# A change to a kernel

A Trainium2 kernel in raw Bass. Each change is traced through the code before it is run; then its result is given, and at the end why.

## The inputs

From the reference program:

~~~python
kernel_name = 'mk_cond_resid_d4_seqx_r4_4c448d'
~~~

The reference program's inputs, by name, type and shape:

~~~text
x: float32 [4, 512, 256]
itok_B_0_8: int32 [4]
itok_B_0_7: int32 [4]
itok_B_0_2: int32 [4]
L0_cond_W1: float32 [10, 256, 64]
L0_cond_b1: float32 [10, 64]
L0_cond_W2: float32 [10, 64, 256]
L0_cond_b2: float32 [10, 256]
L0_cond_gamma: float32 [10, 256]
L0_cond_beta: float32 [10, 256]
L1_cond_weight: float32 [8, 256, 256]
L1_cond_bias: float32 [8, 256]
L2_cond_expert_wi: float32 [4, 256, 1024]
L2_cond_expert_wo: float32 [4, 1024, 256]
L2_cond_share_wi: float32 [3, 256, 1024]
L2_cond_share_wo: float32 [3, 1024, 256]
L2_cond_gate_vecs: float32 [3, 4]
L2_cond_gate_w1: float32 [1024, 256]
L2_cond_gate_w2: float32 [256, 4]
L3_cond_W1: float32 [256, 64]
L3_cond_b1: float32 [64]
L3_cond_v: float32 [64]
~~~

## The kernel

This version passes the check below. Parts that the changes do not touch are left out, as marked.

~~~python
from contextlib import ExitStack
import concourse.bass as bass
from concourse import mybir
ALU = mybir.AluOpType
ACT = mybir.ActivationFunctionType
AX = mybir.AxisListType
F32 = mybir.dt.float32
F32R = mybir.dt.float32r
BF16 = mybir.dt.bfloat16
I32 = mybir.dt.int32
P = 128
NEG = -1e30
LN_EPS = 1e-5
GATE_TEMP = 0.1
class Steps:
    def __init__(self, sem, names, first=0):
        self.sem, self.names, self.first = sem, names.split(), first
    def at(self, i, name):
        return i * len(self.names) + (self.names.index(name) + 1 - self.first * len(self.names))
# ... lines 20 to 25 left out
):
    B, S, D = x.shape
    KD = D // P
    R = S // P
    A = L0_W1.shape[2]
    F = L2_share_wi.shape[2]
    CH = F // P
    NETS = 2 + L2_share_wi.shape[0]
    NG = NETS - 1
    SLOTS = NETS * CH
    PAIRS = SLOTS // 2
    RING = 4
# ... lines 38 to 41 left out
    NE = L2_gate_vecs.shape[1]
    assert 2 * A == P
    assert PAIRS % RING == 0 and HALVES % 2 == 0 and HP == 2
    A_SLOT = dict(xT=24, hid=26, subj_w=27, adapt=28, stats=29, xb=31, norm=30, normT=32, x1_hi=33, x1_lo=35, y=36, base=37)
# ... lines 46 to 48 left out
    HB = 3
    LAG = HB - 1
    NET_AT = (2, 0, 1, 3, 4)
    GROUP_AT = (0, 1, 1, 2, 3)
    GROUP_FIRST = (0, CH, 3 * CH, 4 * CH)
    GROUP_END = (CH, 3 * CH, 4 * CH, 5 * CH)
    GATE_OF = (1, 0, 2, 3)
    GROUP_BANKS = ((1, 0), (2, 0), (1, 0), (2, 0))
    LATE_TSUM = SLOTS - CH
# ... lines 58 to 64 stand in the diff
        def psum(name, shape):
            return ctx.enter_context(nc.psum_tensor(name, shape, F32))
        def sem(name):
            return ctx.enter_context(nc.semaphore(name))
        ident = sb("ident", [P, P])
        ones = sb("ones", [P, P])
        rel_sign = sb("rel_sign", [P, P], BF16)
        G = 32
# ... lines 73 to 100 left out
        x_rows = sb("x_rows", [P, R, D])
        w1 = sb("w1", [P, KD, A])
        w1_st = sb("w1_st", [P, KD, 2 * A], F32R)
        ONE_HI, ONE_LO = A, A + G
        w2 = sb("w2", [A, D])
        b2 = sb("b2", [ONE_HI + 1, D])
        w2_hi = sb("w2_hi", [2 * A, D], F32R)
        w2_lo = sb("w2_lo", [ONE_LO + 1, D], F32R)
# ... lines 109 to 112 left out
        subj_wT_hi = sb("subj_wT_hi", [P, KD, D], F32R)
        subj_wT_lo = sb("subj_wT_lo", [P, KD, D], F32R)
# ... lines 115 to 117 left out
        hT_hi = sb("hT_hi", [ONE_LO + 1, S], F32R)
        hT_both = sb("hT_both", [2 * A, S], F32R)
        norm = sb("norm", [P, R, D])
        stats = sb("stats", [P, R, 6])
        aggr = sb("aggr", [P, R, 2])
        neg_mean = sb("neg_mean", [P, R])
        neg_shift = sb("neg_shift", [P, R])
# ... lines 125 to 127 left out
        rstd = sb("rstd", [P, R])
# ... lines 129 to 135 left out
        raw_wo = sb("raw_wo", [P, 2, CH // 2, D])
        wi_hi = sb("wi_hi", [P, RING, KD, 2 * P], F32R)
        wi_lo = sb("wi_lo", [P, RING, KD, 2 * P], F32R)
        wo_hi = sb("wo_hi", [P, RING, 2, D], F32R)
# ... lines 140 to 153 left out
        score_col = sb("score_col", [P, R])
# ... lines 155 to 184 left out
        ps_hid = psum("ps_hid", [P, HB, S])
        ps_net = psum("ps_net", [P, 3, S])
# ... lines 187 to 190 left out
        w1_in, b1_in, b2_in, w2_in, beta_in, gamma_in = sem("w1_in"), sem("b1_in"), sem("b2_in"), sem("w2_in"), sem("beta_in"), sem("gamma_in")
        raw_in = [sem("raw_in0"), sem("raw_in1")]
        zeros_ready, const_ready, const_step, rel_ready, att_w_ready = (
            sem("zeros_ready"), sem("const_ready"), sem("const_step"), sem("rel_ready"), sem("att_w_ready"))
        par_step, par_exp_done, mix_ready = sem("par_step"), sem("par_exp_done"), sem("mix_ready")
        x2_hi_ready, x2_lo_ready = sem("x2_hi_ready"), sem("x2_lo_ready")
        w_hi_ready, w_lo_ready, end_wo_lo_ready = sem("w_hi_ready"), sem("w_lo_ready"), sem("end_wo_lo_ready")
        hid_done, hid_hi_ready, hid_lo_ready = sem("hid_done"), sem("hid_hi_ready"), sem("hid_lo_ready")
        net_chunk_done = sem("net_chunk_done")
        base_ready = sem("base_ready")
        evac_act = Steps(sem("evac_act"), "g0 g1 g2 g3")
        evac_dve = Steps(sem("evac_dve"), "g0 g1 g2 g3")
        a_pe = Steps(sem("a_pe"), "xT0 xT1 hid subj_wT adapt0 adapt1 normT0 normT1 y0 y1", 1)
        a_act = Steps(sem("a_act"), "xhi0 xhi1 hid_below hid_up subj_w_hi x1hi0 x1hi1", 1)
# ... lines 205 to 215 stand in the diff
        c_dve = Steps(sem("c_dve"), "gate_max gate_rec gates comb00 comb10 comb01 comb11 comb02 comb12 comb03 comb13 x3lo0 x3lo1 mask "
                                    "val_hi val_lo att_sum att_hi att_lo diag score_col prefix max1 suffix tops top below sel own bias max2 edge_hi edge_lo arg "
                                    "wgt_hi phi plo wgt_lo tsum_lo den0 rden0 out0 out1 den1 rden1 out2 out3")
        e_pe = Steps(sem("e_pe"), "gate_h logits rows0 att0 att1 score_row0 score_row1 rows1 score_col tsum out0 out1 out2 out3")
        e_act = Steps(sem("e_act"), "last0 gate_h gate_exp gated0 gated1 x3hi0 x3hi1 att0 att1 rows0 val_hi0 rows1 score_col val_hi1 "
                                    "late0 late1 edge wgt0 wgt_hi0 exp0 wgt1 wgt_hi1 tsum_hi exp1 late2 late3")
        e_dve = Steps(sem("e_dve"), "mask gate_max gate_rec gates comb0 comb1 comb2 comb3 mid last1 ones x3lo0 x3lo1 "
                                    "late_den0 late_rden0 prefix0 max10 prefix1 max11 suffix1 suffix0 tops top below sel own bias "
                                    "max20 edge_hi edge_lo arg0 max21 arg1 phi0 plo0 late_den1 late_rden1 tsum_lo phi1 plo1 "
                                    "den0 rden0 out0 out1 den1 rden1 out2 out3")
        e_pool = Steps(sem("e_pool"), "comb0 comb1 val_lo0 val_lo1 wgt_lo0 late0 late1 wgt_lo1 late2 late3")
        block = ctx.enter_context(nc.Block())
        def f32(ap):
            return ap.bitcast(F32)
# ... lines 230 to 263 left out
        def c_buffers(final):
            return (x_rows, values_in(wi_hi[:]), values_in(wi_lo[:])) if final else (x3_rows, val_hi, val_lo)
        def par_of(i):
            return par[:, i * NPAR:(i + 1) * NPAR]
        def expert_weight(b, net):
            return par[:, b * NPAR + net:b * NPAR + net + 1]
        def out_bank(t, mode):
            if mode == "late":
                return ps_net[:, (2, 1)[t % 2], 0:VW]
            if mode == "final" and t >= 2:
                return ps_hid[:, t - 2, 0:VW]
            return ps_side[:, t % 2, 0:VW]
        def side_by_side(weights):
            return weights[:, :, 0:A], weights[:, :, A:2 * A]
        def set_bias_row(v, dve, here, done):
            one = slice(ONE_HI, ONE_HI + 1)
            done(v.tensor_copy(w2_lo[one], b2[one]))
            here("b2_hi")
            done(v.tensor_tensor(w2_lo[ONE_LO:ONE_LO + 1], b2[one], f32(w2_lo[one]), ALU.subtract))
        @block.sync
        def _(sp):
            lang_row, subj_row, type_row = (a.rearrange("(o b) -> o b", o=1) for a in (lang_id, subj_id, type_id))
            def load_x(i):
                sp.dma_start(x_rows[:], x[bass.ds(i, 1)].rearrange("o (r p) d -> p (o r) d", p=P)).then_inc(x_in, 16)
            def load_params(i):
                lang = sp.value_load(lang_row[0:1, bass.ds(i, 1)], min_val=0, max_val=L0_W1.shape[0] - 1)
# ... lines 290 to 297 stand in the diff
                    subj = sp.value_load(subj_row[0:1, bass.ds(i, 1)], min_val=0, max_val=L1_weight.shape[0] - 1)
                    su = bass.ds(subj, 1)
                    if not (isinstance(i, int) and i == 0):
                        sp.dma_start(subj_w[:], L1_weight[su].rearrange("o (k p) d -> p (o k) d", p=P)).then_inc(subj_in, 16)
                    sp.dma_start(subj_b[:], L1_bias[su].rearrange("o (k p) -> p (o k)", p=P)).then_inc(subj_b_in, 16)
            def load_resident():
                sp.dma_start(type_bc_i[:], type_id.rearrange("(o b) -> o b", o=1).to_broadcast([P, B])).then_inc(types_in, 16)
                sp.dma_start(gate_vecs[:], L2_gate_vecs.rearrange("(o t) e -> o (t e)", o=1).to_broadcast([P, NT * NE])).then_inc(small_in, 16)
                with nc.allow_non_contiguous_dma(reason="two vectors, one element to a partition"):
                    sp.dma_start(att_b[:], L3_b1.rearrange("(a o) -> a o", o=1)).then_inc(small_in, 16)
                    for part in (slice(0, A), slice(A, P)):
                        sp.dma_start(att_v[part], L3_v.rearrange("(a o) -> a o", o=1)).then_inc(small_in, 16)
                sp.dma_start(att_w[:], L3_W1.rearrange("(k p) a -> p k a", p=P)).then_inc(small_in, 16)
                sp.dma_start(gate_w2[:], L2_gate_w2.rearrange("(k p) g -> p k g", p=P)).then_inc(gate_in, 16)
                sp.dma_start(gate_w1[:], L2_gate_w1.rearrange("(c p) d -> p c d", p=P)).then_inc(gate_in, 16)
            def load_half(b, h, kind):
                slot, net, part = h % 2, NET_AT[h // 2], h % 2
                if not (isinstance(b, int) and b == 0 and h < 2):
                    sp.wait_ge(w_lo_ready, b * PAIRS + HP * (h - 1))
# ... lines 317 to 322 left out
                sp.dma_start(raw_wi[:, slot], wi.rearrange("o (k p) f -> p (o k) f", p=P)).then_inc(raw_in[slot], 16)
                sp.dma_start(raw_wo[:, slot], wo.rearrange("o (c p) d -> p (o c) d", p=P)).then_inc(raw_in[slot], 16)
            def store(i, half, final=False):
                _, _, dve_s, n = c_steps(i, final)
                sp.wait_ge(dve_s.sem, dve_s.at(n, f"out{2 * half + 1}"))
# ... lines 328 to 332 left out
            def batch(b, first, last):
                kind = None
                for h in range(HALVES):
# ... lines 336 to 341 left out
                    if h == 4 and not last:
                        if first:
                            sp.wait_ge(x2_lo_ready, KD)
                        else:
                            sp.wait_ge(a_dve.sem, a_dve.at(b, "x2T1"))
# ... lines 347 to 356 left out
            for half in range(2):
                sp.wait_ge(e_pool.sem, e_pool.at(0, f"late{2 * half + 1}"))
                store_rows(LATE, half, norm)
                store(B - 1, half, True)
            sp.wait_ge(out_stored, 32 * B)
        @block.tensor
        def _(pe):
            mm = nc.tensor.matmul
# ... lines 365 to 382 left out
            def transpose_half(bank, src, h):
                for k in range(KD):
                    for r in range(R // 2):
                        c = k * HS + r * P
                        last = nc.tensor.transpose(bank[:, c:c + P], src[:, h * R // 2 + r, k * P:(k + 1) * P], ident[:])
                return last
            def transpose_subj(bank, with_identity=False):
                for k in range(KD):
                    for o in range(KD):
                        c = k * D + o * P
                        last = nc.tensor.transpose(bank[:, c:c + P], subj_w[:, o, k * P:(k + 1) * P], ident[:])
                        if with_identity and k == o:
                            last = mm(bank[:, c:c + P], ident[:], ident[:], start=False, stop=True, skip_group_check=True)
                return last
            def adapt_half(bank, h):
                for r in (2 * h, 2 * h + 1):
                    c = slice((r % 2) * D, (r % 2 + 1) * D)
                    rows = slice(r * P, (r + 1) * P)
# ... lines 401 to 406 stand in the diff
                    if k == 0:
                        pe.wait_ge(x_in, 16 * i)
                    if after_c:
                        pe.wait_ge(c_dve.sem, c_dve.at(i - 2, "out3"))
                    for r in range(R):
                        last = nc.tensor.transpose(ps_side[:, k, r * P:(r + 1) * P], x_rows[:, r, k * P:(k + 1) * P], ident[:])
                    last.then_inc(a_pe.sem, 1)
                if slot == A_SLOT["subj_w"]:
                    pe.wait_ge(subj_in, 16 * (i + 1))
                    pe.wait_ge(a_dve.sem, a_dve.at(i, "xlo1"))
                    transpose_subj(ps_side[:, 1]).then_inc(a_pe.sem, 1)
                if slot == A_SLOT["hid"]:
                    pe.wait_ge(a_act.sem, a_act.at(i, "xhi1"))
                    pe.wait_ge(a_dve.sem, a_dve.at(i, "xlo0"))
                    pe.wait_ge(a_pool.sem, a_pool.at(i, "w1_lo"))
                    product_both(ps_side[:, 0], w1_st, (a_dve.sem, a_dve.at(i, "xlo1"))).then_inc(a_pe.sem, 1)
                if slot == A_SLOT["adapt"]:
                    for t in range(2):
                        if t == 0:
                            pe.wait_ge(a_pool.sem, a_pool.at(i, "w2_lo"))
                            pe.wait_ge(a_act.sem, a_act.at(i, "hid_up"))
                            pe.wait_ge(a_dve.sem, a_dve.at(i, "hid_lo"))
                        else:
                            pe.wait_ge(a_dve.sem, a_dve.at(i, "subj_w_lo"))
                        adapt_half(ps_side[:, t], t).then_inc(a_pe.sem, 1)
                if 0 <= slot - A_SLOT["normT"] < KD:
                    k = slot - A_SLOT["normT"]
                    pe.wait_ge(a_dve.sem, a_dve.at(i, "norm"))
# ... lines 435 to 437 left out
                if 0 <= slot - A_SLOT["y"] < KD:
                    o = slot - A_SLOT["y"]
                    pe.wait_ge(a_act.sem, a_act.at(i, "x1hi0"))
                    product(ps_side[:, o], [(subj_wT_hi[:, k, o * P:(o + 1) * P], subj_wT_lo[:, k, o * P:(o + 1) * P],
                                             opT_hi[:, k], opT_lo[:, k]) for k in range(KD)],
                            (a_dve.sem, a_dve.at(i, "x1lo1")), (a_act.sem, a_act.at(i, "x1hi1"))).then_inc(a_pe.sem, 1)
            def prologue():
                warm = ps_hid[:, 2]
                pe.wait_ge(zeros_ready, 1)
                keep_warm(WARM_XT, warm)
                pe.wait_ge(const_ready, 2)
                for h in range(2):
                    pe.wait_ge(x0_in[h], 16)
                    transpose_half(ps_side[:, h], x_rows, h).then_inc(p_pe.sem, 1)
                for h in range(2):
                    rows = rows_half(h)
                    pe.wait_ge(p_act.sem, p_act.at(0, f"xhi{h}"))
                    pe.wait_ge(p_pool.sem, p_pool.at(0, "w1_lo"))
# ... lines 456 to 470 stand in the diff
                        keep_warm(WARM_HALF, warm)
                    pe.wait_ge(p_act.sem, p_act.at(0, f"xb{h}"))
                    pe.wait_ge(p_dve.sem, p_dve.at(0, f"norm{h}"))
                    pe.wait_ge(p_act.sem, p_act.at(0, f"norm{h}"))
                    transpose_half(ps_side[:, h], norm, h).then_inc(p_pe.sem, 1)
                pe.wait_ge(p_dve.sem, p_dve.at(0, "subj_w_lo"))
                for h in range(2):
# ... lines 478 to 480 left out
            def x2_half(h):
                rows, bank = rows_half(h), ps_net[:, h]
                def add(o, lhsT, rhs, start=False, stop=False):
                    return mm(bank[:, o * HS:(o + 1) * HS], lhsT, rhs, start=start, stop=stop, skip_group_check=True)
                pe.wait_ge(p_act.sem, p_act.at(0, f"x1hi{h}"))
# ... lines 486 to 490 left out
                pe.wait_ge(p_dve.sem, p_dve.at(0, f"x1lo{h}"))
# ... lines 492 to 494 left out
                last.then_inc(p_pe.sem, 1)
            def row_product(q, h):
                c, dst, rows = slice(q * P, (q + 1) * P), ps_hid[:, ring(0, q), rows_half(h)], rows_half(h)
# ... lines 498 to 506 left out
            def keep_warm(n, bank):
                for _ in range(n):
                    mm(bank, zeros[:, 0:P], zeros[:], start=True, stop=True)
            def gate_columns(with_last):
                for o in range(KD):
                    cols, dst = slice(o * P, (o + 1) * P), ps_side[:, 0, o:o + 1]
# ... lines 513 to 546 left out
            def attention(slot, i, final):
                if slot == C_SLOT["scores"]:
# ... lines 549 to 551 left out
                    mm(row, att_v_hi[:], att_split[:], start=False, stop=True).then_inc(c_pe.sem, 1)
# ... lines 553 to 630 left out
            def first_product(b, q, first, halved):
# ... lines 632 to 634 left out
                tiles = chunks(q, halved)
# ... lines 636 to 639 left out
                for t, (pair, n, rows, cols) in enumerate(tiles):
                    w, c = pair % RING, slice(n * P, (n + 1) * P)
                    dst = ps_hid[:, ring(b, q), cols]
# ... lines 643 to 660 left out
            def second_product_halved(b, q):
                net, tiles, c = NG - 1, chunks(q, True), q % (CH // 2)
# ... lines 663 to 680 left out
            def second_product(b, q, first, halved):
# ... lines 682 to 687 left out
                for k in range(KD):
                    if opens:
                        bank_free(b, net, k)
                    cols, dst = slice(k * P, (k + 1) * P), ps_net[:, GROUP_BANKS[net][k]]
# ... lines 692 to 694 left out
                for k in range(KD):
                    cols, dst = slice(k * P, (k + 1) * P), ps_net[:, GROUP_BANKS[net][k]]
# ... lines 697 to 720 left out
        def _(act):
# ... lines 722 to 736 left out
                    act.wait_ge(a_pe.sem, a_pe.at(i, "subj_wT"))
# ... lines 738 to 776 left out
                act.wait_ge(e_pe.sem, e_pe.at(0, "score_col"))
# ... lines 778 to 795 left out
            def last_gates(slot):
# ... lines 797 to 803 left out
                if slot == END_GATE + 1:
                    act.wait_ge(e_dve.sem, e_dve.at(0, "gates"))
                    for n in range(NG - 2):
                        half = netT[:, n, :, rows_half(1)]
                        fn(half, half, ACT.Copy, scale=gates[:, GATE_OF[n]:GATE_OF[n] + 1]).then_inc(e_act.sem, 1)
            def last_rows():
                x3_end, vh, _ = c_buffers(True)
                for h in range(2):
                    act.wait_ge(e_dve.sem, e_dve.at(0, "last1" if h else "comb3"))
                    fn(opT_hi[:, :, rows_half(h)], x3T[:, :, rows_half(h)], ACT.Copy).then_inc(e_act.sem, 1)
                for h in range(2):
                    act.wait_ge(e_pe.sem, e_pe.at(0, f"att{h}"))
                    fn(attT[:, rows_half(h)], ps_hid[0:A, h, 0:HS], ACT.Tanh, bias=att_b[:]).then_inc(e_act.sem, 1)
                for h in range(2):
# ... lines 818 to 822 left out
                    fn(vh[:, 2 * h:2 * h + 2, 0:D], x3_end[:, 2 * h:2 * h + 2], ACT.Copy).then_inc(e_act.sem, 1)
            def late_out(half):
                act.wait_ge(e_dve.sem, e_dve.at(0, f"late_rden{half}"))
                for t in (2 * half, 2 * half + 1):
                    fn(norm[:, t], out_bank(t, "late")[:, 0:D], ACT.Copy, scale=rden_late[:, t:t + 1]).then_inc(e_act.sem, 1)
            def last_probabilities():
                edge_exp(e_dve, e_act, 0)
                for h in range(2):
# ... lines 831 to 835 left out
                    fn(wgt_st[:, 1, rows_half(h)], wgt[:, 1, rows_half(h)], ACT.Copy).then_inc(e_act.sem, 1)
# ... lines 837 to 842 left out
            def split_weights(b, p, free):
# ... lines 844 to 850 left out
                if net < 2:
                    act.wait_ge(mix_ready, 1)
                    fn(wo_hi[:, w], raw, ACT.Copy, scale=expert_weight(b, net))
                    fn(raw, raw, ACT.Copy, scale=expert_weight(b, net)).then_inc(w_hi_ready, 1)
                else:
                    fn(wo_hi[:, w], raw, ACT.Copy).then_inc(w_hi_ready, 1)
            def split_x2(b):
                for k in range(KD):
                    act.wait_ge(a_dve.sem, a_dve.at(b, f"x2T{k}"))
                    fn(x2T_hi[:, k], next_x2T[:, k], ACT.Copy).then_inc(x2_hi_ready, 1)
            def evacuate(b, net):
# ... lines 862 to 864 left out
                fn(netT[:, net, 1], ps_net[:, GROUP_BANKS[net][1]], ACT.Copy).then_inc(evac_act.sem, 1)
            def batch(b, first, last):
                for q in range(SLOTS):
# ... lines 868 to 870 left out
                    fn(hid_hi[:, ring(b, q)], ps_hid[:, ring(b, q)], ACT.Relu).then_inc(hid_hi_ready, 1)
                    if first and q == 0:
                        act.wait_ge(par_step, 2)
                        fn(gate_prob[:], gate_prob[:], ACT.Exp, scale=1.0 / GATE_TEMP).then_inc(par_exp_done, 1)
# ... lines 875 to 888 left out
                        last_gates(q)
                if not last:
                    act.wait_ge(base_ready, b + 1)
                    split_x2(b + 1)
                    evacuate(b, NG - 1)
            def halves(bank):
                return bank.rearrange("p (k s) -> p k s", k=KD)
# ... lines 896 to 901 stand in the diff
                act.wait_ge(p_pe.sem, p_pe.at(0, f"xT{h}"))
                fn(opT_hi[:, :, rows_half(h)], halves(ps_side[:, h]), ACT.Copy).then_inc(p_act.sem, 1)
            net, cols = NET_AT[0] - 2, slice(0, F // 2)
            act.dma_start(raw_wi[:, 0], L2_share_wi[net:net + 1, :, cols].rearrange("o (k p) f -> p (o k) f", p=P)).then_inc(raw_in[0], 16)
            act.dma_start(raw_wo[:, 0], L2_share_wo[net:net + 1, cols].rearrange("o (c p) d -> p (o c) d", p=P)).then_inc(raw_in[0], 16)
            act.wait_ge(b1_in, 16)
# ... lines 908 to 939 stand in the diff
                for o in range(KD):
                    last = fn(x2T_hi[:, o, rows_half(h)], halves(ps_net[:, h])[:, o], ACT.Identity, bias=subj_b[:, o:o + 1])
                last.then_inc(x2_hi_ready, 1)
            split_weights(0, 2, False)
            batch(0, True, False)
            for b in range(1, B - 1):
                batch(b, False, False)
# ... lines 947 to 952 left out
        def _(dve):
            v = nc.vector
            def stage_a(slot, i):
                def here(name):
                    dve.wait_ge(a_dve.sem, a_dve.at(i, name))
# ... lines 958 to 960 left out
                if 0 <= slot - A_SLOT["xT"] < KD:
                    k = slot - A_SLOT["xT"]
                    dve.wait_ge(a_act.sem, a_act.at(i, f"xhi{k}"))
                    v.tensor_tensor(opT_lo[:, k], ps_side[:, k], f32(opT_hi[:, k]), ALU.subtract).then_inc(a_dve.sem, 1)
                if slot == A_SLOT["xT"] + 1:
                    dve.wait_ge(w2_in, 16 * (i + 1))
                    v.tensor_copy(w2_hi[0:A], w2[:]).then_inc(a_dve.sem, 1)
                    v.tensor_copy(w2_hi[A:P], w2[:]).then_inc(a_dve.sem, 1)
                    dve.wait_ge(b2_in, 16 * (i + 1))
                    set_bias_row(v, dve, here, lambda ins: ins.then_inc(a_dve.sem, 1))
                if slot == A_SLOT["hid"]:
# ... lines 972 to 976 left out
                    v.tensor_scalar(hT_hi[0:A], hT[:], 0.0, None, ALU.max).then_inc(a_dve.sem, 1)
                    here("hid_hi")
                    v.scalar_tensor_tensor(out=hT_both[A:P], in0=hT[:], scalar=0.0, in1=f32(hT_hi[0:A]),
                                           op0=ALU.max, op1=ALU.subtract).then_inc(a_dve.sem, 1)
                if slot == A_SLOT["subj_w"]:
                    dve.wait_ge(a_act.sem, a_act.at(i, "subj_w_hi"))
                    v.tensor_tensor(subj_wT_lo[:].rearrange("p k d -> p (k d)"), ps_side[:, 1],
                                    f32(subj_wT_hi[:].rearrange("p k d -> p (k d)")), ALU.subtract).then_inc(a_dve.sem, 1)
                if slot == A_SLOT["adapt"]:
                    for t in range(2):
                        dve.wait_ge(a_pe.sem, a_pe.at(i, f"adapt{t}"))
                        rows = slice(2 * t, 2 * t + 2)
                        v.tensor_tensor(norm[:, rows].rearrange("p r d -> p (r d)"), ps_side[:, t],
                                        x_rows[:, rows].rearrange("p r d -> p (r d)"), ALU.add).then_inc(a_dve.sem, 1)
                if slot == A_SLOT["stats"]:
                    here("sum1")
                    norm_steps(slice(0, R), here, lambda ins: ins.then_inc(a_dve.sem, 1))
# ... lines 994 to 1000 left out
                if slot == A_SLOT["norm"]:
                    dve.wait_ge(a_pool.sem, a_pool.at(i, "rstd"))
# ... lines 1003 to 1005 left out
                if 0 <= slot - A_SLOT["normT"] < KD:
# ... lines 1007 to 1009 left out
                    v.scalar_tensor_tensor(out=x1T[:, k], in0=ps_side[:, k], scalar=gamma[:, k:k + 1], in1=xbT[:, k],
                                           op0=ALU.mult, op1=ALU.add).then_inc(a_dve.sem, 1)
                if slot == A_SLOT["x1_lo"]:
                    here("x1T1")
                    for k in range(KD):
                        dve.wait_ge(a_act.sem, a_act.at(i, f"x1hi{k}"))
                        v.tensor_tensor(opT_lo[:, k], x1T[:, k], f32(opT_hi[:, k]), ALU.subtract).then_inc(a_dve.sem, 1)
# ... lines 1017 to 1067 left out
                def here(name):
                    dve.wait_ge(c_dve.sem, c_dve.at(i, name))
# ... lines 1070 to 1114 left out
                def here(name):
                    dve.wait_ge(dve_s.sem, dve_s.at(n, name))
# ... lines 1117 to 1122 left out
                dve.wait_ge(col_ready.sem, col_ready.at(n, "score_col"))
# ... lines 1124 to 1141 left out
                def here(name):
                    dve.wait_ge(c_dve.sem, c_dve.at(i, name))
# ... lines 1144 to 1185 left out
                def here(name):
                    dve.wait_ge(e_dve.sem, e_dve.at(0, name))
# ... lines 1188 to 1230 left out
            def output(n, i, mode):
                pe_s, _, dve_s, m = c_steps(i, mode == "final")
                par_c, x3_c = par_of(i), c_buffers(mode == "final")[0]
                tiles = (2 * n, 2 * n + 1)
                dve.wait_ge(pe_s.sem, pe_s.at(m, f"out{tiles[1]}"))
# ... lines 1236 to 1241 left out
                for t in tiles:
                    v.scalar_tensor_tensor(out=out_rows[:, t], in0=out_bank(t, mode)[:, 0:D], scalar=rden[:, t:t + 1], in1=x3_c[:, t],
                                           op0=ALU.mult, op1=ALU.add).then_inc(dve_s.sem, 1)
            step = [0]
            def link(ins):
                step[0] += 1
                ins.then_inc(par_step, 1)
                dve.wait_ge(par_step, step[0])
            def parameters(slot):
                par_v = par[:].rearrange("p (b n) -> p b n", n=NPAR)
                if slot == 0:
                    dve.wait_ge(small_in, 80)
                    link(v.tensor_reduce(gv_max[:], gate_vecs[:].rearrange("p (t e) -> p t e", e=NE), AX.X, ALU.max))
                    for t in range(NT):
                        ins = v.tensor_scalar(gate_prob[:, t * NE:(t + 1) * NE], gate_vecs[:, t * NE:(t + 1) * NE], gv_max[:, t:t + 1], None, ALU.subtract)
                    link(ins)
                if slot == 1:
# ... lines 1259 to 1261 left out
                    for t in range(NT):
                        ins = v.tensor_scalar(gate_prob[:, t * NE:(t + 1) * NE], gate_prob[:, t * NE:(t + 1) * NE],
                                              gv_sum[:, t:t + 1], None, ALU.mult)
                    link(ins)
                if slot == 2:
                    dve.wait_ge(types_in, 16)
                    link(v.tensor_copy(type_bc[:], type_bc_i[:]))
                    for t in range(NT):
                        ins = v.tensor_scalar(onehot[:, :, t], type_bc[:], float(t), None, ALU.is_equal)
                    link(ins)
                if slot == 3:
                    for e in range(2):
                        diag = gate_prob[:, e:e + (NT - 1) * (NE + 1) + 1:NE + 1]
                        for t in range(NT):
                            ins = v.tensor_scalar(pick[:, :, t], onehot[:, :, t], diag[:, t:t + 1], None, ALU.mult)
# ... lines 1277 to 1293 left out
                if slot == 8:
                    for c in range(0, P, G):
                        ins = v.tensor_scalar(tile_sign[c:c + G], tile_i[c:c + G], float(c), 1.0, ALU.add, ALU.min)
# ... lines 1297 to 1300 left out
            def norm_steps(rows, here, done):
# ... lines 1302 to 1305 left out
                v.tensor_tensor(mean[:, rows], stats[:, rows, 1], stats[:, rows, 4], ALU.add)
                v.tensor_tensor(mean_gap[:, rows], stats[:, rows, 1], stats[:, rows, 4], ALU.subtract)
                done(v.tensor_tensor(var_eps[:, rows], stats[:, rows, 2], stats[:, rows, 5], ALU.add))
                here("sums")
                v.tensor_scalar(mean[:, rows], mean[:, rows], 0.5, None, ALU.mult)
                v.scalar_tensor_tensor(out=mean_gap[:, rows], in0=mean_gap[:, rows], scalar=0.25, in1=mean_gap[:, rows], op0=ALU.mult, op1=ALU.mult)
                done(v.tensor_scalar(var_eps[:, rows], var_eps[:, rows], 1.0 / D, LN_EPS, ALU.mult, ALU.add))
                here("mean")
                done(v.tensor_tensor(var_eps[:, rows], var_eps[:, rows], mean_gap[:, rows], ALU.add))
            def prologue():
                def here(name):
                    dve.wait_ge(p_dve.sem, p_dve.at(0, name))
                def done(ins):
# ... lines 1319 to 1334 stand in the diff
                    done(last)
                    here(f"aggr{h}")
                    v.tensor_scalar(neg_mean[:, rows], aggr[:, rows, 0], -1.0, None, ALU.mult)
                    done(v.tensor_scalar(var_eps[:, rows], aggr[:, rows, 1], LN_EPS, None, ALU.add))
# ... lines 1339 to 1345 stand in the diff
                        last = v.scalar_tensor_tensor(out=x1T[:, k, rows_half(h)], in0=halves(ps_side[:, h])[:, k], scalar=gamma[:, k:k + 1],
                                                      in1=xbT[:, k, rows_half(h)], op0=ALU.mult, op1=ALU.add)
                    done(last)
                def x1_lo(h):
                    rows = rows_half(h)
                    dve.wait_ge(p_act.sem, p_act.at(0, f"x1hi{h}"))
                    done(v.tensor_tensor(opT_lo[:, :, rows], x1T[:, :, rows], f32(opT_hi[:, :, rows]), ALU.subtract))
                def x2_lo(h):
                    rows = rows_half(h)
                    dve.wait_ge(subj_b_in, 16)
                    dve.wait_ge(x2_hi_ready, h + 1)
                    for o in range(KD):
                        last = v.scalar_tensor_tensor(out=x2T_lo[:, o, rows], in0=halves(ps_net[:, h])[:, o], scalar=subj_b[:, o:o + 1],
                                                      in1=f32(x2T_hi[:, o, rows]), op0=ALU.add, op1=ALU.subtract)
                    last.then_inc(x2_lo_ready, 1)
                dve.wait_ge(w1_in, 16)
                done(v.tensor_copy(side_by_side(w1_st)[0], w1[:]))
# ... lines 1363 to 1389 stand in the diff
            def split_x2(b):
                for k in range(KD):
                    dve.wait_ge(x2_hi_ready, KD * b + k + 1)
                    v.tensor_tensor(x2T_lo[:, k], next_x2T[:, k], f32(x2T_hi[:, k]), ALU.subtract).then_inc(x2_lo_ready, 1)
            def evacuate(b, net):
                dve.wait_ge(net_chunk_done, b * SLOTS + GROUP_END[net])
                v.tensor_copy(netT[:, net, 0], ps_net[:, GROUP_BANKS[net][0]]).then_inc(evac_dve.sem, 1)
            def add_gate_terms(i, net):
                if net == 0:
                    dve.wait_ge(gate_in, 32)
                for k in (0, 1):
# ... lines 1401 to 1403 left out
                    if net == 0 and k == 0:
                        v.tensor_scalar(gate_acc[:], weight, row, None, ALU.mult).then_inc(gate_sum.sem, 1)
                    else:
                        dve.wait_ge(gate_sum.sem, gate_sum.at(i, f"g{net}k{k}") - 1)
                        v.scalar_tensor_tensor(out=gate_acc[:], in0=weight, scalar=row, in1=gate_acc[:],
                                               op0=ALU.mult, op1=ALU.add).then_inc(gate_sum.sem, 1)
            def split_end_wo(p):
                w, half, t = p % RING, p // HP, slice(2 * (p % HP), 2 * (p % HP) + 2)
                dve.wait_ge(w_hi_ready, (B - 1) * PAIRS + p + 1)
                v.tensor_tensor(wo_lo[:, w], raw_wo[:, half % 2, t], f32(wo_hi[:, w]), ALU.subtract).then_inc(end_wo_lo_ready, 1)
            def batch(b, first, last):
                for q in range(SLOTS):
                    dve.wait_ge(hid_hi_ready, b * SLOTS + q + 1)
                    v.scalar_tensor_tensor(out=hid_lo[:, ring(b, q)], in0=ps_hid[:, ring(b, q)], scalar=0.0, in1=f32(hid_hi[:, ring(b, q)]),
                                           op0=ALU.max, op1=ALU.subtract).then_inc(hid_lo_ready, 1)
# ... lines 1419 to 1430 left out
                        split_end_wo(p)
                    if last and q == SLOTS - CH + 2:
                        add_gate_terms(b, NG - 2)
                    if last:
                        last_gates(q)
                if not last:
                    split_x2(b + 1)
# ... lines 1438 to 1444 stand in the diff
            v.memset(f32(hT_hi[A:ONE_LO + 1]), 0.0).then_inc(const_step, 1)
            v.memset(f32(w2_lo[A:ONE_LO + 1]), 0.0)
            dve.wait_ge(const_step, 1)
            for one in (ONE_HI, ONE_LO):
                v.memset(f32(hT_hi[one:one + 1]), 1.0)
            v.memset(f32(val_hi[:, :, D:VW]), 1.0)
            v.memset(f32(val_lo[:, :, D:VW]), 0.0).then_inc(const_step, 1)
# ... lines 1452 to 1462 left out
        def _(pool):
            g = nc.gpsimd
            def stage_a(slot, i):
                if slot == A_SLOT["xT"]:
                    pool.wait_ge(a_dve.sem, a_dve.at(i, "w1_hi"))
                    g.tensor_tensor(side_by_side(w1_st)[1], w1[:], f32(side_by_side(w1_st)[0]), ALU.subtract).then_inc(a_pool.sem, 1)
                    pool.wait_ge(a_dve.sem, a_dve.at(i, "w2_hi"))
                    g.tensor_tensor(w2_lo[0:A], w2[:], f32(w2_hi[0:A]), ALU.subtract).then_inc(a_pool.sem, 1)
                if slot == A_SLOT["stats"]:
                    pool.wait_ge(a_dve.sem, a_dve.at(i, "var_eps"))
                    g.tensor_tensor(rstd[:], var_eps[:], half_pow[:], ALU.pow).then_inc(a_pool.sem, 1)
            def last_rows():
# ... lines 1475 to 1482 left out
                pool.wait_ge(e_dve.sem, e_dve.at(0, "ones"))
                for h in range(2):
                    t = slice(2 * h, 2 * h + 2)
                    pool.wait_ge(e_act.sem, e_act.at(0, f"val_hi{h}"))
                    g.tensor_tensor(vl[:, t, 0:D], x3_end[:, t], f32(vh[:, t, 0:D]), ALU.subtract).then_inc(e_pool.sem, 1)
                for h in range(2):
# ... lines 1489 to 1491 left out
                    g.tensor_tensor(wgt_st[part, 1, j], wgt[part, 1, j], f32(wgt_st[part, 1, j]), ALU.subtract).then_inc(e_pool.sem, 1)
                    pool.wait_ge(e_pool.sem, e_pool.at(0, f"wgt_lo{h}"))
                    for t in (2 * h, 2 * h + 1):
                        pool.wait_ge(e_act.sem, e_act.at(0, f"late{t}"))
                        g.tensor_tensor(norm[:, t], norm[:, t], x3_rows[:, t], ALU.add).then_inc(e_pool.sem, 1)
            def split_weights(b, p):
                w, half = p % RING, p // HP
                pool.wait_ge(w_hi_ready, b * PAIRS + p + 1)
                c = slice((p % HP) * 2 * P, (p % HP + 1) * 2 * P)
                t = slice(2 * (p % HP), 2 * (p % HP) + 2)
                if split_by_vector(b, p):
                    g.tensor_tensor(wi_lo[:, w], raw_wi[:, half % 2, :, c], f32(wi_hi[:, w]), ALU.subtract).then_inc(w_lo_ready, 1)
                    return
                g.tensor_tensor(wi_lo[:, w], raw_wi[:, half % 2, :, c], f32(wi_hi[:, w]), ALU.subtract)
                g.tensor_tensor(wo_lo[:, w], raw_wo[:, half % 2, t], f32(wo_hi[:, w]), ALU.subtract).then_inc(w_lo_ready, 1)
# ... lines 1507 to 1520 left out
            g.memset(ident[:], 0.0).then_inc(const_ready, 1)
            pool.wait_ge(const_ready, 1)
            g.affine_select(out=ident[:], in_=ident[:], compare_op=ALU.not_equal, fill=1.0, base=0,
                            pattern=[[-1, P]], channel_multiplier=1).then_inc(const_ready, 1)
            g.memset(half_pow[:], -0.5)
            g.iota(jcol_i[:], pattern=[[P, R]], base=0, channel_multiplier=1).then_inc(const_ready, 1)
            pool.wait_ge(const_ready, 3)
            pool.wait_ge(p_dve.sem, p_dve.at(0, "w1_hi"))
            g.tensor_tensor(side_by_side(w1_st)[1], w1[:], f32(side_by_side(w1_st)[0]), ALU.subtract).then_inc(p_pool.sem, 1)
            pool.wait_ge(w2_in, 16)
# ... lines 1531 to 1536 stand in the diff
                g.tensor_tensor(rstd[:, rows], var_eps[:, rows], half_pow[:, rows], ALU.pow).then_inc(p_pool.sem, 1)
                pool.wait_ge(p_pool.sem, p_pool.at(0, f"rstd{h}"))
                g.tensor_tensor(neg_shift[:, r], neg_mean[:, r], rstd[:, r], ALU.mult).then_inc(p_pool.sem, 1)
            for p in range(AHEAD):
                split_weights(0, p)
            pool.wait_ge(small_in, 80)
            g.tensor_copy(att_v_bc[:], att_v[:].to_broadcast([P, P]))
# ... lines 1544 to 1546 left out
            g.tensor_tensor(att_v_lo[:], att_v_bc[0:A], f32(att_v_hi[0:A]), ALU.subtract)
            g.tensor_tensor(side_by_side(att_w_st)[1], att_w[:], f32(side_by_side(att_w_st)[0]), ALU.subtract).then_inc(att_w_ready, 1)
# ... lines 1549 to 1552 left out
            g.tensor_scalar(jcol[:, 1], jcol_i[:], -1.0, float(S), ALU.mult, ALU.add).then_inc(rel_ready, 1)
# ... lines 1554 to 1580 left out
~~~

## The check

Each version is built for the chip and then run in the instruction-level simulator with its race detector on. The run must end, and the outputs must be finite and agree with the reference within bounds. A version can fail by a data race, a semaphore race, a deadlock, NaN or inf, wrong values, a read of memory that it has not written, or a refusal by the build. The simulator fills memory that was never written with NaN and refuses most reads of bytes that still belong to an earlier tile.

## Change 1, to the kernel above

~~~diff
--- before.py
+++ after.py
@@ -58,7 +58,7 @@
     HS = S // 2
     HALF0_END = SLOTS - CH // 2 - 1
     END_BASE, END_GATE = SLOTS // 2 + 2, HALF0_END + 2
-    WARM_XT, WARM_ADAPT, WARM_SUBJ, WARM_NORM, WARM_HALF, WARM_OUT = 7, 2, 2, 5, 5, 6
+    WARM_XT, WARM_NORM, WARM_HALF, WARM_OUT = 7, 3, 7, 6
     with ExitStack() as ctx:
         def sb(name, shape, dt=F32):
             return ctx.enter_context(nc.sbuf_tensor(name, shape, dt))
@@ -205,11 +205,11 @@
         a_dve = Steps(sem("a_dve"), "w1_hi xlo0 xlo1 w2_hi w2_up b2_hi b2_lo hid_sum hid_hi hid_lo subj_w_lo sum0 sum1 stats sums mean var_eps "
                                     "norm xb0 xb1 x1T0 x1T1 x1lo0 x1lo1 x2T0 x2T1", 1)
         a_pool = Steps(sem("a_pool"), "w1_lo w2_lo rstd", 1)
-        p_pe = Steps(sem("p_pe"), "xT0 xT1 hid0 hid1 adapt0 adapt1 subj_wT normT0 normT1 y0 y1")
-        p_act = Steps(sem("p_act"), "xhi0 xhi1 hid0 hid1 w2_up hup0 hup1 xb0 xb1 subj_w_hi norm0 norm1 x1hi0 x1hi1")
-        p_dve = Steps(sem("p_dve"), "w1_hi xlo0 xlo1 b2_hi b2_lo hhi0 hlo0 hhi1 hlo1 sum0 stats0 aggr0 var_eps0 sum1 norm0 "
-                                    "stats1 aggr1 var_eps1 x1T0 norm1 subj_w_lo x1T1 x1lo0 x1lo1")
-        p_pool = Steps(sem("p_pool"), "w1_lo w2_hi w2_lo rstd0 shift0 rstd1 shift1")
+        p_pe = Steps(sem("p_pe"), "xT0 xT1 hid0 hid1 adapt0 subj_wT adapt1 normT0 normT1 y0 y1")
+        p_act = Steps(sem("p_act"), "xhi0 xhi1 hid0 hid1 hup0 hup1 xb0 subj_w_hi norm0 xb1 norm1 x1hi0 x1hi1")
+        p_dve = Steps(sem("p_dve"), "w1_hi xlo0 xlo1 w2_up hhi0 hlo0 hhi1 hlo1 stats0 aggr0 var_eps0 subj_w_lo norm0 "
+                                    "stats1 aggr1 var_eps1 x1T0 norm1 x1lo0 x1T1 x1lo1")
+        p_pool = Steps(sem("p_pool"), "w1_lo w2_hi w2_lo b2_hi b2_lo rstd0 shift0 rstd1 shift1")
         gate_sum = Steps(sem("gate_added"), "g0k0 g0k1 g1k0 g1k1 g2k0 g2k1 g3k0 g3k1")
         c_pe = Steps(sem("c_pe"), "gate_h logits rows0 rows1 att score_row tsum out0 out1 out2 out3")
         c_act = Steps(sem("c_act"), "gate_h gate_exp x3hi0 x3hi1 rows0 rows1 att_below att edge wgt exp tsum_hi")
@@ -290,8 +290,8 @@
                 la = bass.ds(lang, 1)
                 with nc.allow_non_contiguous_dma(reason="a few vectors, one element to a partition"):
                     sp.dma_start(w1[:], L0_W1[la].rearrange("o (k p) a -> p (o k) a", p=P)).then_inc(w1_in, 16)
+                    sp.dma_start(w2[:], L0_W2[la].rearrange("o a d -> (o a) d")).then_inc(w2_in, 16)
                     sp.dma_start(b1[:], L0_b1[la].rearrange("o a -> a o")).then_inc(b1_in, 16)
-                    sp.dma_start(w2[:], L0_W2[la].rearrange("o a d -> (o a) d")).then_inc(w2_in, 16)
                     sp.dma_start(b2[ONE_HI:ONE_HI + 1], L0_b2[la]).then_inc(b2_in, 16)
                     sp.dma_start(beta[:], L0_beta[la].rearrange("o (k p) -> p (o k)", p=P)).then_inc(beta_in, 16)
                     sp.dma_start(gamma[:], L0_gamma[la].rearrange("o (k p) -> p (o k)", p=P)).then_inc(gamma_in, 16)
@@ -401,6 +401,19 @@
                     mm(bank[:, c], hT_hi[:, rows], w2_lo[:], start=True, stop=False)
                     last = mm(bank[:, c], hT_both[:, rows], w2_hi[:], start=False, stop=True)
                 return last
+            def adapted_rows(bank, h):
+                tiles = [(bank[:, j * D:(j + 1) * D], 2 * h + j) for j in range(2)]
+                for dst, r in tiles:
+                    mm(dst, ident[:], x_rows[:, r], start=(r == 2 * h), stop=False, skip_group_check=True)
+                pe.wait_ge(p_pool.sem, p_pool.at(0, "w2_hi"))
+                pe.wait_ge(p_dve.sem, p_dve.at(0, f"hlo{h}"))
+                pe.wait_ge(p_act.sem, p_act.at(0, f"hup{h}"))
+                for dst, r in tiles:
+                    mm(dst, hT_both[:, r * P:(r + 1) * P], w2_hi[:], start=False, stop=False, skip_group_check=True)
+                pe.wait_ge(p_pool.sem, p_pool.at(0, "b2_lo"))
+                for dst, r in tiles:
+                    last = mm(dst, hT_hi[:, r * P:(r + 1) * P], w2_lo[:], start=False, stop=True, skip_group_check=True)
+                return last
             def stage_a(slot, i, after_c):
                 if 0 <= slot - A_SLOT["xT"] < KD:
                     k = slot - A_SLOT["xT"]
@@ -456,15 +469,10 @@
                     w1_hi, w1_lo = side_by_side(w1_st)
                     product(ps_hid[0:A, h, 0:HS], [(w1_hi[:, k], w1_lo[:, k], opT_hi[:, k, rows], opT_lo[:, k, rows]) for k in range(KD)],
                             (p_dve.sem, p_dve.at(0, f"xlo{h}"))).then_inc(p_pe.sem, 1)
-                keep_warm(WARM_ADAPT, warm)
-                for h in range(2):
-                    pe.wait_ge(p_pool.sem, p_pool.at(0, "w2_lo"))
-                    pe.wait_ge(p_dve.sem, p_dve.at(0, f"hlo{h}"))
-                    pe.wait_ge(p_act.sem, p_act.at(0, f"hup{h}"))
-                    adapt_half(ps_net[:, h], h).then_inc(p_pe.sem, 1)
-                keep_warm(WARM_SUBJ, warm)
+                adapted_rows(ps_net[:, 0], 0).then_inc(p_pe.sem, 1)
                 pe.wait_ge(subj_in, 16)
                 transpose_subj(ps_net[:, 2], True).then_inc(p_pe.sem, 1)
+                adapted_rows(ps_net[:, 1], 1).then_inc(p_pe.sem, 1)
                 keep_warm(WARM_NORM, warm)
                 for h in range(2):
                     if h == 1:
@@ -896,6 +904,8 @@
             for h in range(2):
                 rows = slice(h * R // 2, (h + 1) * R // 2)
                 act.dma_start(x_rows[:, rows], x[0:1, rows_half(h)].rearrange("o (r p) d -> p (o r) d", p=P)).then_inc(x0_in[h], 16)
+            act.wait_ge(zeros_ready, 2)
+            fn(score_col[:, 0:1], ones[:, 0:1], ACT.Copy)
             subj = act.value_load(subj_id.rearrange("(o b) -> o b", o=1)[0:1, 0:1], min_val=0, max_val=L1_weight.shape[0] - 1)
             act.dma_start(subj_w[:], L1_weight[bass.ds(subj, 1)].rearrange("o (k p) d -> p (o k) d", p=P)).then_inc(subj_in, 16)
             for h in range(2):
@@ -908,32 +918,32 @@
             for h in range(2):
                 act.wait_ge(p_pe.sem, p_pe.at(0, f"hid{h}"))
                 fn(hT[:, rows_half(h)], ps_hid[0:A, h, 0:HS], ACT.Relu, bias=b1[:]).then_inc(p_act.sem, 1)
-            act.wait_ge(p_pool.sem, p_pool.at(0, "w2_hi"))
-            fn(w2_hi[A:P], f32(w2_hi[0:A]), ACT.Copy).then_inc(p_act.sem, 1)
             for h in range(2):
                 act.wait_ge(p_dve.sem, p_dve.at(0, f"hhi{h}"))
                 fn(hT_both[0:A, rows_half(h)], f32(hT_hi[0:A, rows_half(h)]), ACT.Copy).then_inc(p_act.sem, 1)
             act.wait_ge(beta_in, 16)
-            for h in range(2):
+            def x_beta(h):
                 for k in range(KD):
                     last = fn(xbT[:, k, rows_half(h)], halves(ps_side[:, h])[:, k], ACT.Identity, bias=beta[:, k:k + 1])
                 last.then_inc(p_act.sem, 1)
-            act.wait_ge(p_pe.sem, p_pe.at(0, "subj_wT"))
-            fn(subj_wT_hi[:].rearrange("p k d -> p (k d)"), ps_net[:, 2], ACT.Copy).then_inc(p_act.sem, 1)
             def normalise(h):
                 act.wait_ge(p_pool.sem, p_pool.at(0, f"shift{h}"))
                 r = 2 * h
-                fn(norm[:, r], norm[:, r], ACT.Identity, bias=neg_shift[:, r:r + 1], scale=rstd[:, r:r + 1]).then_inc(p_act.sem, 1)
+                fn(norm[:, r], ps_net[:, h, 0:D], ACT.Identity, bias=neg_shift[:, r:r + 1], scale=rstd[:, r:r + 1]).then_inc(p_act.sem, 1)
             def x1_hi(h):
                 act.wait_ge(p_dve.sem, p_dve.at(0, f"x1T{h}"))
                 fn(opT_hi[:, :, rows_half(h)], x1T[:, :, rows_half(h)], ACT.Copy).then_inc(p_act.sem, 1)
+            x_beta(0)
+            act.wait_ge(p_pe.sem, p_pe.at(0, "subj_wT"))
+            fn(subj_wT_hi[:].rearrange("p k d -> p (k d)"), ps_net[:, 2], ACT.Copy).then_inc(p_act.sem, 1)
             normalise(0)
+            x_beta(1)
             split_weights(0, 0, False)
             normalise(1)
             x1_hi(0)
             fn(wi_hi[:, 1], raw_wi[:, 0, :, 2 * P:4 * P], ACT.Copy)
+            fn(wo_hi[:, 1], raw_wo[:, 0, 2:4], ACT.Copy).then_inc(w_hi_ready, 1)
             x1_hi(1)
-            fn(wo_hi[:, 1], raw_wo[:, 0, 2:4], ACT.Copy).then_inc(w_hi_ready, 1)
             act.wait_ge(subj_b_in, 16)
             for h in range(2):
                 act.wait_ge(p_pe.sem, p_pe.at(0, f"y{h}"))
@@ -1319,16 +1329,13 @@
                     ins.then_inc(p_dve.sem, 1)
                 def halves(bank):
                     return bank.rearrange("p (k s) -> p k s", k=KD)
-                def add_x(h):
+                def statistics(h):
                     dve.wait_ge(p_pe.sem, p_pe.at(0, f"adapt{h}"))
-                    t = slice(2 * h, 2 * h + 2)
-                    done(v.tensor_tensor(norm[:, t].rearrange("p r d -> p (r d)"), ps_net[:, h], x_rows[:, t].rearrange("p r d -> p (r d)"), ALU.add))
-                    here(f"sum{h}")
-                def statistics(h):
+                    for j in range(2):
+                        last = v.bn_stats(stats[:, 2 * h + j], ps_net[:, h, j * D:(j + 1) * D])
+                    done(last)
+                def variance(h):
                     rows = slice(2 * h, 2 * h + 2)
-                    for r in (2 * h, 2 * h + 1):
-                        last = v.bn_stats(stats[:, r], norm[:, r])
-                    done(last)
                     here(f"stats{h}")
                     for r in (2 * h, 2 * h + 1):
                         last = v.bn_aggr(aggr[:, r], stats[:, r])
@@ -1339,7 +1346,7 @@
                 def normalise(h):
                     r = 2 * h + 1
                     dve.wait_ge(p_pool.sem, p_pool.at(0, f"rstd{h}"))
-                    done(v.tensor_scalar(norm[:, r], norm[:, r], aggr[:, r, 0:1], rstd[:, r:r + 1], ALU.subtract, ALU.mult))
+                    done(v.tensor_scalar(norm[:, r], ps_net[:, h, D:2 * D], aggr[:, r, 0:1], rstd[:, r:r + 1], ALU.subtract, ALU.mult))
                 def add_norm(h):
                     dve.wait_ge(p_pe.sem, p_pe.at(0, f"normT{h}"))
                     for k in range(KD):
@@ -1363,27 +1370,27 @@
                 for h in range(2):
                     dve.wait_ge(p_act.sem, p_act.at(0, f"xhi{h}"))
                     done(v.tensor_tensor(opT_lo[:, :, rows_half(h)], halves(ps_side[:, h]), f32(opT_hi[:, :, rows_half(h)]), ALU.subtract))
-                dve.wait_ge(b2_in, 16)
-                set_bias_row(v, dve, here, done)
+                dve.wait_ge(w2_in, 16)
+                done(v.tensor_copy(w2_hi[A:P], w2[:]))
                 for h in range(2):
                     rows = rows_half(h)
                     dve.wait_ge(p_act.sem, p_act.at(0, f"hid{h}"))
                     done(v.tensor_copy(hT_hi[0:A, rows], hT[:, rows]))
                     here(f"hhi{h}")
                     done(v.tensor_tensor(hT_both[A:P, rows], hT[:, rows], f32(hT_hi[0:A, rows]), ALU.subtract))
-                add_x(0)
                 statistics(0)
-                add_x(1)
+                variance(0)
+                dve.wait_ge(p_act.sem, p_act.at(0, "subj_w_hi"))
+                done(v.tensor_tensor(subj_wT_lo[:].rearrange("p k d -> p (k d)"), ps_net[:, 2],
+                                     f32(subj_wT_hi[:].rearrange("p k d -> p (k d)")), ALU.subtract))
                 normalise(0)
                 statistics(1)
+                variance(1)
                 dve.wait_ge(gamma_in, 16)
                 add_norm(0)
                 normalise(1)
-                dve.wait_ge(p_act.sem, p_act.at(0, "subj_w_hi"))
-                done(v.tensor_tensor(subj_wT_lo[:].rearrange("p k d -> p (k d)"), ps_net[:, 2],
-                                     f32(subj_wT_hi[:].rearrange("p k d -> p (k d)")), ALU.subtract))
+                x1_lo(0)
                 add_norm(1)
-                x1_lo(0)
                 x1_lo(1)
                 x2_lo(0)
                 x2_lo(1)
@@ -1438,7 +1445,7 @@
                     evacuate(b, NG - 1)
                     add_gate_terms(b, NG - 1)
             v.memset(zeros[:], 0.0).then_inc(zeros_ready, 1)
-            v.memset(ones[:], 1.0)
+            v.memset(ones[:], 1.0).then_inc(zeros_ready, 1)
             v.memset(f32(edge_st[:]), 0.0)
             v.memset(prefix_max[:, 0:1], NEG)
             v.memset(suffix_max[:, S:S + 1], NEG)
@@ -1531,6 +1538,8 @@
             g.tensor_copy(w2_hi[0:A], w2[:]).then_inc(p_pool.sem, 1)
             pool.wait_ge(p_pool.sem, p_pool.at(0, "w2_hi"))
             g.tensor_tensor(w2_lo[0:A], w2[:], f32(w2_hi[0:A]), ALU.subtract).then_inc(p_pool.sem, 1)
+            pool.wait_ge(b2_in, 16)
+            set_bias_row(g, pool, lambda name: pool.wait_ge(p_pool.sem, p_pool.at(0, name)), lambda ins: ins.then_inc(p_pool.sem, 1))
             for h in range(2):
                 rows, r = slice(2 * h, 2 * h + 2), slice(2 * h, 2 * h + 1)
                 pool.wait_ge(p_dve.sem, p_dve.at(0, f"var_eps{h}"))
~~~

### Trace

1. Hunks in order.
 - Constants: WARM_ADAPT and WARM_SUBJ go; WARM_NORM becomes 3, WARM_HALF 7.
 - Step lists p_pe, p_act, p_dve, p_pool are rewritten.
 - SP: the w2 load moves ahead of b1.
 - PE: `adapted_rows` adds x through `ident` into ps_net banks 0 and 1; the subject transpose (bank 2) moves between the two halves.
 - ACT: a dummy Copy into score_col after `zeros_ready` 2; the w2_hi upper copy is removed; `x_beta` is split; `normalise` reads ps_net; wo_hi slot 1 moves ahead of `x1_hi(1)`.
 - DVE: `add_x` goes; statistics and `normalise` read ps_net; w2_hi[A:P] is copied here; the order changes.
 - DVE constants: the ones memset increments `zeros_ready`.
 - Pool: `set_bias_row` is now issued with `g`.

2. Do the counts match the issue order?
 - DVE issues w1_hi 1, xlo0 2, xlo1 3, w2_up 4, hhi0 5, hlo0 6, hhi1 7, hlo1 8, stats0 9, aggr0 10, var_eps0 11, subj_w_lo 12, norm0 13, stats1 14, aggr1 15, var_eps1 16, x1T0 17, norm1 18, x1lo0 19, x1T1 20, x1lo1 21. That is the new list.
 - ACT issues xhi0, xhi1, hid0, hid1, hup0, hup1, xb0, subj_w_hi, norm0, xb1, norm1, x1hi0, x1hi1: 13, equal to its list.
 - Pool gives w1_lo, w2_hi, w2_lo, b2_hi, b2_lo, then rstd and shift twice: 9, equal.
 - PE gives adapt0 5, subj_wT 6, adapt1 7, as listed.

3. Accumulation in `adapted_rows(ps_net[:, 0], 0)`. HS = S/2 and a bank of S columns holds two tiles of D.
 - r = 0 has `start=(r == 2 * h)` true; r = 1 has it false. Does r = 1 add to old data? The Trainium skill's PSUM page says a first matmul clears the written bits of the whole bank on its quadrants, so r = 1 finds clear bits and overwrites.
 - The next four matmuls all have start False and accumulate. For h = 1 the same runs with r = 2 and r = 3 in bank 1.
 - `ident` as lhsT with x_rows[:, r] as rhs yields x_rows[:, r] itself. The sum is x plus the old product, which is what `add_x` formed.

4. Who writes the operands first?
 - x_rows: PE already waited on `x0_in[h]` for the transposes.
 - w2_hi[0:A]: the Pool "w2_hi" wait. w2_hi[A:P]: DVE step 4, covered by `hlo0` at 6. The removed ACT copy was its only other source in the prologue, and DVE now waits on `w2_in`, 16 before reading w2.
 - hT_both: the lower half by hup, the upper by hlo.
 - w2_lo: "b2_lo" is Pool step 5, after w2_lo at 3. Every read row has a writer and a wait.

5. Bias row on Pool. DVE zeroes w2_lo[A:ONE_LO+1] with an unsignalled memset. Can Pool write rows 64 and 96 before it?
 - Pool first passes `p_dve.at(0, "w1_hi")`, which DVE issues after its constants. The skill calls the VectorE queue strict FIFO, and that increment fires at completion, so the memset precedes it.
 - The second bias instruction reads w2_lo[64]; `here("b2_hi")` waits on p_pool 4. That matters because consecutive Pool instructions are not a barrier.
 - Its inputs start at partition 64 and its output at 96. The skill does not say that Pool forbids a shifted output; it says each core serves its own partitions. This remains a small doubt for the build.
 - b2 is guarded by `b2_in`, 16. All operands are SBUF.

6. Reuse of ps_net. `x2_half(0)` overwrites bank 0 after x1hi0. ACT's read of bank 0 is norm0, 9, before x1hi0, 12. DVE's read is norm0, 13, before x1T0, 17, on which x1hi0 waits. For bank 1, x1hi1 waits on x1T1, 20, after norm1, 18. The writes are ordered after both readers.
 - Bank 2 is read by subj_w_hi and then by subj_w_lo, which waits on it.

7. Do ACT and DVE meet in one bank? ACT `normalise(0)` reads `ps_net[:, h, 0:D]` after shift0; DVE reads `ps_net[:, h, D:2 * D]` after rstd0. Nothing orders the two.
 - Both are reads, on disjoint columns of bank 0. No value depends on their order, so no byte is in a data race. The skill's PSUM page warns that reads against reads in one bank × quadrant collide on hardware.
 - The same pair recurs for h = 1 in bank 1, where DVE reads after `add_norm(0)`. The printed check names a bank conflict without saying whether read pairs count. This is the riskiest point of the change; no line closes the hardware warning.

8. Is there a cycle?
 - PE adapt0 needs hup0, hlo0 and b2_lo, none of which waits on later PE work. subj_wT needs only `subj_in`. adapt1 needs hlo1 and hup1, both issued before DVE statistics and ACT x_beta.
 - DVE subj_w_lo waits for ACT 8, which needs xb0 and PE 6. DVE norm0 needs rstd0 from var_eps0.
 - ACT norm0 needs shift0; xb1 reads ps_side bank 1, untouched until normT1. ACT norm1 needs shift1, hence var_eps1, 16, before any x1hi wait on DVE. DVE x1T0 needs normT0, hence norm0 and xb0 only. x1lo0 needs x1hi0, which needs x1T0, 17. x1T1 needs normT1, hence norm1 on both engines.
 - The chain runs forward throughout. The w_hi_ready increment moves earlier but stays second on ACT.

9. Is the norm buffer complete for `transpose_half`? ACT writes rows 0 and 2, DVE rows 1 and 3, and PE waits on both norm{h}. bn_stats and tensor_scalar each take one PSUM tensor input, which is allowed.

10. The dummy Copy. `ones` is the second DVE increment of `zeros_ready`; PE's wait at 1 still means zeros, since both increments come in order from DVE. score_col's dummy value is written long before its real writers; some of those lines are left out.

11. Weighing. Counts, operand coverage, written bits and bank reuse all hold. The remaining risks are the unordered ACT and DVE reads of one bank, then the shifted Pool output. The riskiest new write, `x2_half` over ps_net, is closed by the x1hi waits. The paired reads touch disjoint columns and write nothing there, so the forecast is a pass, with a bank-conflict report as the main alternative.

Verdict before the run: it passes the check (chance of passing: 62 in 100).

### Result

The version failed with a data race.

~~~text
PsumBankConflict: PSUM bank conflict (core 0): Activation READ(ps_net) and the earlier DVE READ(ps_net) both use PSUM bank 3, partitions 0-31, and nothing orders them: the earlier instruction is DVE instruction #27 and engine Activation is only synchronized with DVE instructions through #25.
Prior Instruction I-4975 : DVE TensorScalarPtr wait:S[p_pool]>=6 out=[dt.float32@norm_set+256:[[1024, 128], [1, 256]]] in=[dt.float32@ps_net_set+256:[[1536, 128], [1, 256]], dt.float32@aggr_set+2:[[8, 128], [1, 1]], dt.float32@rstd_set+1:[[4, 128], [1, 1]]] op0=AluOpType.subtract reverse0=False op1=AluOpType.mult reverse1=False apply_transpose=False is_tensor_scalar_addr=False is_scalar_tensor_tensor=False is_tensor_tensor_scan=False negate_second_output=False  update:S[p_dve]++1
Current Instruction I-3817 : ACT Activation wait:S[p_pool]>=7 out=[dt.float32@norm_set:[[1024, 128], [1, 256]]] in=[dt.float32@ps_net_set:[[1536, 128], [1, 256]], dt.float32@neg_shift_set:[[4, 128], [1, 1]], dt.float32@rstd_set:[[4, 128], [1, 1]], 0] func=ActivationFunctionType.Identity  update:S[p_act]++1
~~~

## Trying a fix

Step 7 found this fault and called it the riskiest point. In the message, DVE's `normalise(0)` (instruction #27, p_pool >= 6) and ACT's (p_pool >= 7) read ps_net bank 0, reported as PSUM bank 3; ACT is synchronized only through #25. The repair must cover both pairs, h = 0 and h = 1.

~~~diff
--- before.py
+++ after.py
@@ -929,4 +929,5 @@
             def normalise(h):
                 act.wait_ge(p_pool.sem, p_pool.at(0, f"shift{h}"))
+                act.wait_ge(p_dve.sem, p_dve.at(0, f"norm{h}"))
                 r = 2 * h
                 fn(norm[:, r], ps_net[:, h, 0:D], ACT.Identity, bias=neg_shift[:, r:r + 1], scale=rstd[:, r:r + 1]).then_inc(p_act.sem, 1)
~~~

ACT now reads each bank only after DVE's norm0 (13) or norm1 (18) has completed, and no count changes. The new risk is a cycle. DVE norm0 needs rstd0; DVE norm1 follows x1T0, which needs normT0 and thus ACT's xb0 and norm0, all issued before ACT's norm1. `x1_hi(0)` comes after it, so the chain stays forward. A later fault, hidden until now, is the main remaining doubt. Chance of passing: 87 in 100.

The patched version passed the check.

The pass confirms that ordering ACT's `normalise(h)` after DVE's clears the conflict and closes no cycle; the patched version was not run on a chip. The patch cures the fault in both halves and keeps every part of the change. It gives up the overlap of the two `normalise` reads: ACT's norm1 now also waits behind DVE's `add_norm(0)`. That h = 1 would have failed by itself was not shown.

## Why change 1 failed

The deciding rule comes from the Trainium skill's PSUM page: two engines may not access one bank and 32-partition quadrant at once, reads against reads included, even at disjoint columns. Before change 1 both instructions read `norm[:, r]` in SBUF, filled by `add_x`, so they shared no bank. On a chip overlapping reads would do harm: that page reports error 1004 and mostly wrong data for colliding readers (not run here).

The trace in hindsight. Step 7 found the exact pair and said "Nothing orders the two." It then argued "No value depends on their order, so no byte is in a data race" and left open "whether read pairs count". Its statement that "The printed check names a bank conflict" is false: the check printed above names a data race and no bank conflict, and the run reports the conflict as a data race. The PSUM page that the step cited gives wrong data for colliding readers, so values can depend on the overlap.

Step 11 repeated the error by weighing "disjoint columns" as a reason to pass. It did list the paired reads first among the remaining risks, in agreement with step 7. Its "riskiest new write", `x2_half`, is a write that no hunk of change 1 alters, though the reads it must follow are new.

The shifted Pool output doubted in step 5 stays in the patched version, so the check accepted it.

To carry over. When a change makes ScalarE and VectorE read PSUM directly instead of an SBUF copy, check that the two reads are in different banks or quadrants or ordered by a semaphore; read-only access and disjoint columns do not excuse a shared bank and quadrant.
